# A change to a kernel

A Trainium2 kernel in raw Bass. Each change is traced through the code before it is run; then its result is given, and at the end why.

## The reference

~~~python
import numpy as np
import jax
import jax.numpy as jnp
def _softmax(x, axis=-1):
    return jax.nn.softmax(x, axis=axis)
def _gelu(x):
    return jax.nn.gelu(x, approximate=True)
def _silu(x):
    return jax.nn.silu(x)
def _sigmoid(x):
    return jax.nn.sigmoid(x)
def _layernorm(x, axis=-1, eps=1e-05):
    m = jnp.mean(x, axis=axis, keepdims=True)
    v = jnp.var(x, axis=axis, keepdims=True)
    return (x - m) / jnp.sqrt(v + eps)
def _scatter_add(tgt, idx, src, axis=0):
    return tgt.at[idx].add(src)
def _segment_sum(src, seg, n):
    return jax.ops.segment_sum(src, seg, n)
kernel_name = 'mk_gnn_preln_d2_gnn_r8_c65a3f'
def setup_inputs(seed: int=0):
    np.random.seed(seed)
    _w = jnp.asarray
    def _rec_inputs():
        import jax
        import jax.numpy as jnp
        _gk = jax.random.key(seed)
        x = -0.000202 + 1 * jax.random.normal(jax.random.fold_in(_gk, 1), (12500, 128), jnp.float32)
        _s = jax.random.randint(jax.random.fold_in(_gk, 2), (100000,), 0, 12500, jnp.int32)
        _d = jax.random.randint(jax.random.fold_in(_gk, 3), (100000,), 0, 12500, jnp.int32)
        _loop = jnp.arange(12500, dtype=jnp.int32)
        src = jnp.concatenate([_s, _d, _loop])
        dst = jnp.concatenate([_d, _s, _loop])
        _o = jnp.argsort(dst, stable=True)
        src = src[_o]
        dst = dst[_o]
        edge_attr_128 = -5.16925e-05 + 1.00005 * jax.random.normal(jax.random.fold_in(_gk, 11), (212500, 128), jnp.float32)
        return (x, src, dst, edge_attr_128)
    x, src, dst, edge_attr_128 = _rec_inputs()
    def _L0_gnn_setup():
        import jax, jax.numpy as jnp
        import numpy as np
        N_NODES = 6250
        N_EDGES = 200000
        IN_F = 128
        HEADS = 4
        HEAD_DIM = 32
        NEG_SLOPE = 0.2
        key = jax.random.key(seed)
        k1, k2, k3, k4 = jax.random.split(key, 4)
        x = jax.random.normal(k1, (N_NODES, IN_F), dtype=jnp.float32)
        edge_index = jax.random.randint(k2, (2, N_EDGES), 0, N_NODES, dtype=jnp.int64)
        W = jax.random.normal(k3, (HEADS * HEAD_DIM, IN_F), dtype=jnp.float32) * (1.0 / np.sqrt(IN_F))
        a = jax.random.normal(k4, (HEADS, 2 * HEAD_DIM), dtype=jnp.float32) * (1.0 / np.sqrt(2 * HEAD_DIM))
        return {'x': x, 'edge_index': edge_index, 'W': W, 'a': a}
    _L0_gnn_all = _L0_gnn_setup()
    _L0_gnn_in = {k: v for k, v in _L0_gnn_all.items() if k in ('W', 'a')}
    del _L0_gnn_all
    def _L1_gnn_setup():
        import jax, jax.numpy as jnp
        import numpy as np
        N_NODES = 6250
        N_EDGES = 100000
        HIDDEN = 128
        key = jax.random.key(seed)
        ks = jax.random.split(key, 6)
        h = jax.random.normal(ks[0], (N_NODES, HIDDEN), dtype=jnp.float32)
        edge_indices = jax.random.randint(ks[1], (2, N_EDGES), 0, N_NODES, dtype=jnp.int64)
        edge_attr = jax.random.normal(ks[2], (N_EDGES, HIDDEN), dtype=jnp.float32)
        scale = 1.0 / np.sqrt(3 * HIDDEN)
        W_weight = jax.random.normal(ks[3], (3 * HIDDEN, HIDDEN), dtype=jnp.float32) * scale
        b_weight = jnp.zeros((HIDDEN,), dtype=jnp.float32)
        W_gate = jax.random.normal(ks[4], (3 * HIDDEN, HIDDEN), dtype=jnp.float32) * scale
        b_gate = jnp.zeros((HIDDEN,), dtype=jnp.float32)
        return {'h': h, 'edge_indices': edge_indices, 'edge_attr': edge_attr, 'W_weight': W_weight, 'b_weight': b_weight, 'W_gate': W_gate, 'b_gate': b_gate}
    _L1_gnn_all = _L1_gnn_setup()
    _L1_gnn_in = {k: v for k, v in _L1_gnn_all.items() if k in ('W_weight', 'b_weight', 'W_gate', 'b_gate')}
    del _L1_gnn_all
    return {'x': x, 'src': src, 'dst': dst, 'edge_attr_128': edge_attr_128, 'L0_gnn_W': _L0_gnn_in['W'], 'L0_gnn_a': _L0_gnn_in['a'], 'L1_gnn_W_weight': _L1_gnn_in['W_weight'], 'L1_gnn_b_weight': _L1_gnn_in['b_weight'], 'L1_gnn_W_gate': _L1_gnn_in['W_gate'], 'L1_gnn_b_gate': _L1_gnn_in['b_gate']}
def reference(x, src, dst, edge_attr_128, L0_gnn_W, L0_gnn_a, L1_gnn_W_weight, L1_gnn_b_weight, L1_gnn_W_gate, L1_gnn_b_gate):
    import jax
    import jax.numpy as jnp
    def _L0_gnn_ref(x, edge_index, W, a):
        import jax, jax.numpy as jnp
        import numpy as np
        N_NODES = 6250
        N_EDGES = 200000
        IN_F = 128
        HEADS = 4
        HEAD_DIM = 32
        NEG_SLOPE = 0.2
        N = x.shape[0]
        h = (x @ W.T).reshape(N, HEADS, HEAD_DIM)
        src, dst = (edge_index[0], edge_index[1])
        a_src = a[:, :HEAD_DIM]
        a_dst = a[:, HEAD_DIM:]
        h_src = h[src]
        h_dst = h[dst]
        att = jnp.einsum('ehd,hd->eh', h_src, a_src) + jnp.einsum('ehd,hd->eh', h_dst, a_dst)
        att = jax.nn.leaky_relu(att, negative_slope=NEG_SLOPE)
        msgs = att[..., None] * h_src
        out = jax.ops.segment_sum(msgs, dst, num_segments=N)
        return out.reshape(N, HEADS * HEAD_DIM)
    def _L1_gnn_ref(h, edge_indices, edge_attr, W_weight, b_weight, W_gate, b_gate):
        import jax, jax.numpy as jnp
        import numpy as np
        N_NODES = 6250
        N_EDGES = 100000
        HIDDEN = 128
        row = edge_indices[0]
        col = edge_indices[1]
        edge_input = jnp.concatenate([h[row], h[col], edge_attr], axis=-1)
        messages = jax.nn.relu(edge_input @ W_weight + b_weight)
        gates = jax.nn.sigmoid(edge_input @ W_gate + b_gate)
        messages = messages * gates
        h_new = jax.ops.segment_sum(messages, row, num_segments=h.shape[0])
        return h_new
    edge_index = jnp.stack([src, dst])
    h = jnp.maximum(_layernorm(x, axis=-1), 0.0)
    x = x + _L0_gnn_ref(h, edge_index, L0_gnn_W, L0_gnn_a)
    h = jnp.maximum(_layernorm(x, axis=-1), 0.0)
    x = x + _L1_gnn_ref(h, edge_index, edge_attr_128, L1_gnn_W_weight, L1_gnn_b_weight, L1_gnn_W_gate, L1_gnn_b_gate)
    return x
_drawn_inputs = setup_inputs
def setup_inputs(seed=0):
    import zlib
    import numpy as np
    out = dict(_drawn_inputs(seed))
    spreads = {'L1_gnn_b_weight': (0.0, 0.1), 'L1_gnn_b_gate': (0.0, 0.1)}
    factors = {}
    for name, (base, spread) in spreads.items():
        noise = np.random.default_rng([zlib.crc32(name.encode()), seed]).standard_normal(out[name].shape)
        drawn = base * np.exp(spread * noise) if base else spread * noise
        out[name] = jnp.asarray(drawn.astype(out[name].dtype))
    for name, factor in factors.items():
        out[name] = (out[name] * factor).astype(out[name].dtype)
    return out
~~~

## The kernel

This version passes the check below. Parts that the changes do not touch are left out, as marked.

~~~python
from contextlib import ExitStack
import concourse.bass as bass
from concourse import mybir
P = 128
F = 128
HEADS, HD = 4, 32
J = 8
GE = J * P
U = 4
C = 4
PN = 125
NT = C * PN
TW = F + HEADS
YW = 2 * F + 8
XU = 4
B = 32
NODES_IN_BUCKET = 16
# ... lines 18 to 23 stand in the diff
ACT = mybir.ActivationFunctionType
AX = mybir.AxisListType
F32 = mybir.dt.float32
BF16 = mybir.dt.bfloat16
I32 = mybir.dt.int32
def gnn_kernel(nc, x, src, dst, edge_attr, W, a, W_weight, b_weight, W_gate, b_gate, out):
    N, E = x.shape[0], src.shape[0]
    G = -(-E // (GE * U)) * U
# ... lines 32 to 35 left out
    PADDED = [k for k, (g0, n) in enumerate(CH) if g0 + n > FULL]
    T = N // NT
    WINDOWS = -(-N // P)
# ... lines 39 to 44 stand in the diff
    with ExitStack() as ctx:
        def sb(name, shape, dt=F32):
            return ctx.enter_context(nc.sbuf_tensor(name, shape, dt))
        def sem(name):
            return ctx.enter_context(nc.semaphore(name))
        def sems(name, n):
            return [sem(f"{name}{i}") for i in range(n)]
# ... lines 52 to 55 left out
        x1 = dram("x1", [N + P, F])
        table_a = dram("table_a", [N + P, 2 * F])
        table_b = dram("table_b", [N + P, 2 * F])
        parts = dram("parts", [(G + 1) * GE, YW])
        iota_n = sb("iota_n", [P, P])
# ... lines 61 to 67 stand in the diff
        ident_b = sb("ident_b", [P, P], BF16)
        before_b = sb("before_b", [P, 4, P], BF16)
        before_3 = sb("before_3", [B, 4, B])
        ones = sb("ones", [P, P])
# ... lines 72 to 86 left out
        dstf = sb("dstf", [P, GC, J])
        src_i = sb("src_i", [P, GC, J], I32)
# ... lines 89 to 107 stand in the diff
        digits = sb("digits", [P, 2, J, B], BF16)
        hot = sb("hot", [P, 2, 4, B, J], BF16)
# ... lines 110 to 112 left out
        xt = sb("xt", [P, XU, C, F])
# ... lines 114 to 123 left out
        nodes_w = sb("nodes_w", [P, U, 2 * F])
        ea = sb("ea", [P, U, J * F])
        gat = sb("gat", [P, U, J * TW])
        rows = sb("rows", [P, U, J, YW])
        rel = sb("rel", [P, U, J])
# ... lines 129 to 133 left out
        to_edge = sb("to_edge", [P, 2, GE])
        to_node = sb("to_node", [P, 2, GE])
        msg = sb("msg", [P, 2, GE])
        x1w = sb("x1w", [P, F])
        x1o = sb("x1o", [P, F])
        eat = sb("eat", [P, 2, 4 * P])
        ps = ctx.enter_context(nc.psum_tensor("ps", [P, 8, 512], F32))
# ... lines 141 to 144 left out
        ab = rows[:].rearrange("p s j f -> p s (j f)")[:, :, 0:2 * C * 2 * F].rearrange(
            "p s (h c f) -> p s h c f", h=2, c=C)
# ... lines 147 to 154 stand in the diff
        def prep_real(k, s):
            return ea[:, 2 * k + s, :]
        diag = to_edge[:, 0, 0:4 * P].rearrange("p (c n) -> p c n", c=4)
# ... lines 158 to 161 left out
        prep_tmp = msg[:, 0, :]
        consts, weights, w_ps, w_sb = sem("consts"), sem("weights"), sem("w_ps"), sem("w_sb")
        edges_in = sem("edges_in")
        prep_dve, prep_diag, prep_ps = sem("prep_dve"), sem("prep_diag"), sem("prep_ps")
# ... lines 166 to 168 left out
        counted_up, counted_ps = sem("counted_up"), sem("counted_ps")
# ... lines 170 to 178 left out
        past_waits = sem("past_waits")
        pass_dve = sems("pass_dve", 3)
        pass_go, pass_done = sems("pass_go", 3), sems("pass_done", 3)
# ... lines 182 to 185 left out
        dve0, to_node0 = sem("dve0"), sem("to_node0")
        acc_up, copied0 = sem("acc_up"), sem("copied0")
        x1_in, x1_st = sem("x1_in"), sem("x1_st")
        hot_up, turned_ps, turned_sb = sem("hot_up"), sem("turned_ps"), sem("turned_sb")
        counts_ps = sem("counts_ps")
        run_dve, digits_up = sem("run_dve"), sem("digits_up")
        equal_ps, earlier_up, places_ps, picked_up, pos_up = (
            sem("equal_ps"), sem("earlier_up"), sem("places_ps"), sem("picked_up"), sem("pos_up"))
        ea_in, bw_in = sems("ea_in", U), sems("bw_in", U)
        ea_tp, ea_t, z1_up, part_up = sem("ea_tp"), sem("ea_t"), sem("z1_up"), sem("part_up")
        dve1, sidx_up = sem("dve1"), sem("sidx_up")
# ... lines 197 to 206 stand in the diff
        def node_rows(table, t):
            return table[bass.ds(t * NT, NT), :].rearrange("(p c) f -> p (c f)", c=C)
# ... lines 209 to 212 left out
        def _(sp):
# ... lines 214 to 248 left out
            def window_start(g):
                return sp.value_load(win_i[0:1, bass.ds(g, 1)], min_val=0, max_val=N)
# ... lines 251 to 281 left out
            def load_part(turn, g, s, n):
                sp.wait_ge(z1_up, 4 * (U * turn + s + 1))
                sp.sem_inc(past_waits, 1)
                first = window_start(g)
                sp.dma_start(nodes_w[:, s, :], table_b[bass.ds(first, P), :]).then_inc(bw_in[s], 16)
                load_edges(g, s, n)
            with sp.Fori(0, passes) as w:
                sp.wait_ge(pass_go[1], w + 1)
                sp.sem_inc(past_waits, 1)
                with sp.Fori(0, GU - 1) as i:
                    for s in range(U):
                        load_part(w * GU + i, U * i + s, s, GE)
                for s in range(U):
# ... lines 295 to 305 stand in the diff
                with sp.Fori(0, GU) as i:
# ... lines 307 to 314 stand in the diff
                rows_k = slice(k * (N // 4), (k + 1) * (N // 4))
                sp.dma_start(out[rows_k, :].rearrange("(p c) f -> p (c f)", p=PN),
                             x1[rows_k, :].rearrange("(p c) f -> p (c f)", p=PN)).then_inc(finished, 16)
            sp.wait_ge(finished, 64)
        @block.gpsimd
        def _(pool):
            step = [0]
            def const(ins):
                step[0] += 1
                ins.then_inc(consts, 1)
                pool.wait_ge(consts, step[0])
# ... lines 326 to 331 left out
            const(nc.gpsimd.memset(eps[:], EPS))
            const(nc.gpsimd.memset(less_three[:], -3.0))
            const(nc.gpsimd.iota(iota_n[:], [[1, P]], base=0, channel_multiplier=0,
# ... lines 335 to 341 stand in the diff
            const(nc.gpsimd.iota(dump_k[:], [[P, J]], base=G * GE - MIDDLE, channel_multiplier=1,
                                 allow_small_or_imprecise_dtypes=True))
            const(nc.gpsimd.iota(iota_m[:], [[0, 4], [1, B]], base=0, channel_multiplier=0,
# ... lines 345 to 349 left out
            const(nc.gpsimd.affine_select(out=before_3[:], in_=ones[0:B, :].rearrange("p (r n) -> p r n", r=4),
                                          pattern=[[0, 4], [1, B]], compare_op=ALU.is_gt, fill=0.0, base=0,
                                          channel_multiplier=-1))
# ... lines 353 to 439 left out
            with pool.Fori(0, passes) as w:
                with pool.Fori(0, GU) as i:
                    turn = pool.snap(w * GU + i)
                    for s in range(U):
                        q = U * turn + s
                        pool.wait_ge(sidx_up, q + 1)
                        for j in range(J):
                            if j % 2 == 0:
                                pool.wait_ge(part_up, 4 * q + j // 2 + 5)
                                pool.sem_inc(past_waits, 1)
                            nc.gpsimd.indirect_dma_start(
                                out=parts, out_offset=bass.IndirectOffsetOnAxis(ap=sidx[:, s, j:j + 1], axis=0),
                                in_=rows[:, s, j, :], in_offset=None,
                                bounds_check=(G + 1) * GE - 1, oob_is_err=True,
                            ).then_inc(placed[s], 16)
# ... lines 455 to 461 stand in the diff
                with pool.Fori(0, GU) as i:
# ... lines 463 to 479 stand in the diff
            pe.wait_ge(weights, N_WEIGHT)
            pe.transpose(ps[:, 0, 0:F], w0[:], ident[:])
            pe.matmul(ps[:, 1, 0:2 * HEADS], w0[:], a_diag[:], start=True, stop=True)
            pe.matmul(ps[:, 2, 0:2 * F], ones[0:1, :], bias_row[:], start=True, stop=True).then_inc(w_ps, 1)
            pe.wait_ge(prep_diag, 1)
            for c in range(4):
                mmi = pe.matmul(ps[:, 4 + c // 2, (c % 2) * P:(c % 2) * P + P], ones[:], diag[:, c, :],
                                start=True, stop=True)
            mmi.then_inc(prep_ps, 1)
# ... lines 489 to 500 left out
            with pe.Fori(0, GU) as i:
                for s in range(U):
                    pe.wait_ge(hist_hot, U * i + s + 1)
                    for h in range(2):
                        mmi = pe.matmul(ps[:, 0, 2 * F * h:2 * F * (h + 1)],
# ... lines 506 to 508 left out
                    mmi.then_inc(hist_ps, 1)
            pe.matmul(ps[:, 0, :], zero_b[:, 0:P], zero_b[:, 0:2 * 2 * F], start=False, stop=True).then_inc(hist_ps, 1)
            pe.wait_ge(hist_up, 1)
            for h in range(2):
                mmi = pe.matmul(ps[:, 1, 0:B], same[:, h, :], hist[:, h, :], start=(h == 0), stop=(h == 1))
            mmi.then_inc(total_ps, 1)
            pe.wait_ge(first_up, 1)
# ... lines 516 to 522 stand in the diff
                if layer or not isinstance(t, int) or t > 0:
                    pe.wait_ge(node_ht, n)
                pe.wait_ge(node_xn, n + 1)
                for c in range(C):
                    mmi = pe.transpose(tp[:, c * PN:(c + 1) * PN], xn[0:PN, s, c, :], ident[0:PN, 0:PN])
                mmi.then_inc(node_tp, 1)
# ... lines 529 to 634 left out
            with pe.Fori(0, passes) as w:
                spread_rel(1, w * G + w + 1)
                with pe.Fori(0, GU) as i:
                    turn = pe.snap(w * GU + i)
                    for s in range(U):
# ... lines 640 to 642 left out
                        for h in range(2):
                            pe.wait_ge(ea_t, 2 * q + h + 1)
                            for j in range(4 * h, 4 * h + 4):
                                mmi = pe.transpose(ps[:, 2 + h, (j % 4) * P:(j % 4 + 1) * P],
# ... lines 647 to 650 left out
                        pe.wait_ge(bw_in[s], 16 * (turn + 1))
                        for k in range(4):
# ... lines 653 to 655 left out
                            for j in range(2 * k, 2 * k + 2):
                                z = ps[:, 4 + k, (j % 2) * 2 * F:(j % 2 + 1) * 2 * F]
                                pe.matmul(z, eat[:, j // 4, (j % 4) * P:(j % 4 + 1) * P], w_edge[:],
                                          start=True, stop=False)
# ... lines 660 to 693 stand in the diff
                turn_over(s, q)
                if s >= 3 or not first:
                    sum_rows((s - 3) % U, q - 3)
            with pe.Fori(0, passes2) as w:
                for s in range(U):
                    by_src_step(s, w * G + s, w * GU, True)
                with pe.Fori(0, GU - 1) as i:
                    turn = pe.snap(w * GU + i + 1)
# ... lines 702 to 707 left out
        def _(act):
# ... lines 709 to 715 stand in the diff
            act.sem_inc(part_up, 4)
# ... lines 717 to 783 left out
            with act.Fori(0, passes) as w:
                with act.Fori(0, GU) as i:
                    turn = act.snap(w * GU + i)
                    for s in range(U):
                        q = U * turn + s
                        for h in range(2):
                            act.wait_ge(ea_tp, 2 * q + h + 1)
                            nc.scalar.activation(eat[:, h, :], ps[:, 2 + h, :], ACT.Copy).then_inc(ea_t, 1)
                        act.wait_ge(placed[s], 16 * J * turn + 32)
                        for k in range(4):
                            act.wait_ge(z1_up, 4 * U + 4 * q + k + 1)
# ... lines 795 to 850 stand in the diff
            dve.sem_inc(picked_up, 2)
# ... lines 852 to 861 stand in the diff
            step = [0]
            def link(ins):
                step[0] += 1
                ins.then_inc(prep_dve, 1)
                dve.wait_ge(prep_dve, step[0])
# ... lines 867 to 883 left out
            nc.vector.tensor_copy(w0t[:, 0:F], ps[:, 0, 0:F]).then_inc(w_sb, 1)
# ... lines 885 to 902 stand in the diff
                    for h in range(2):
# ... lines 904 to 948 left out
            while d < B:
                link(nc.vector.tensor_copy(total[:, 3 - at, 0:d], total[:, at, 0:d]))
                link(nc.vector.tensor_tensor(total[:, 3 - at, d:B], total[:, at, d:B], total[:, at, 0:B - d], ALU.add))
                at, d = 3 - at, 2 * d
# ... lines 953 to 960 left out
            for b in range(B):
                link(nc.vector.scalar_tensor_tensor(counted[:, (b + 1) % 2, :], place[0:B, :], total[0:B, 3, b:b + 1],
                                                    counted[:, b % 2, :], ALU.is_ge, ALU.add))
            assert B % 2 == 0
# ... lines 965 to 978 stand in the diff
                for c in range(C):
                    ins = nc.vector.bn_stats(stats[0:PN, s, c, :], xt[0:PN, s, c, :])
                ins.then_inc(node_dve, 1)
                dve.wait_ge(node_dve, 2 * n + 1)
                dve.sem_inc(past_waits, 1)
                for c in range(C):
                    ins = nc.vector.bn_aggr(mv[0:PN, s, c, :], stats[0:PN, s, c, :])
                ins.then_inc(node_var, 1)
# ... lines 987 to 989 left out
                for c in range(C):
                    ins = nc.vector.tensor_scalar(xn[0:PN, s, c, :], xt[0:PN, s, c, :], mv[0:PN, s, c, 0:1],
# ... lines 992 to 1002 left out
            def nodes(layer):
                def step(i, s, last=False):
# ... lines 1005 to 1013 left out
                for s in range(XU):
                    step(T // XU - 1, s, last=s == XU - 1)
# ... lines 1016 to 1026 stand in the diff
                nc.vector.tensor_scalar(rel_b[:], ids, win[:, bass.ds(g, 1)], None, ALU.subtract).then_inc(
                    rel_b_up[phase], 1)
                nc.vector.tensor_scalar(rel[:, s % U, :], ids, win[:, bass.ds(g, 1)], None, ALU.subtract).then_inc(
# ... lines 1030 to 1033 left out
            def by_edge(s, iota):
                return nc.vector.tensor_tensor(to_node[:, s % 2, :].rearrange("p (j n) -> p j n", j=J),
                                               iota.unsqueeze(1).to_broadcast([P, J, P]),
                                               rel[:, s % U, :].unsqueeze(2).to_broadcast([P, J, P]), ALU.is_equal)
# ... lines 1038 to 1044 stand in the diff
                    "p g j -> p (g j)")).then_inc(slot_up, 1)
            def pick(s, q, g):
                nc.vector.tensor_tensor(picked[:], ps[:, 7, J * B:2 * J * B].rearrange("p (j b) -> p j b", j=J),
                                        hot[:, s % 2, 2].rearrange("p b j -> p j b"), ALU.mult).then_inc(picked_up, 1)
                dve.wait_ge(picked_up, q + 3)
                nc.vector.tensor_reduce(pos[:, bass.ds(g, 1), :].rearrange("p g j -> p (g j)"), picked[:], AX.X,
                                        ALU.add).then_inc(pos_up, 1)
# ... lines 1052 to 1094 left out
            with dve.Fori(0, passes) as w:
# ... lines 1096 to 1102 left out
                with dve.Fori(0, GU - 1) as i:
                    turn = dve.snap(w * GU + i + 1)
# ... lines 1105 to 1113 left out
                dve.wait_ge(places_ps, q)
# ... lines 1115 to 1121 stand in the diff
                windows(1, w, w + 1)
                relative(1, dst_of(0), 0, 0)
                dve.wait_ge(spread_up[1], w * G + w + 1)
                by_node(0).then_inc(to_edge_up[1], 1)
                with dve.Fori(0, GU) as i:
                    turn = dve.snap(w * GU + i)
                    for s in range(U):
# ... lines 1129 to 1131 left out
                        at = rel[:, s, :]
# ... lines 1133 to 1139 left out
                        nc.vector.scalar_tensor_tensor(inside[:], at, float(P), above[:], ALU.is_lt,
                                                       ALU.mult).then_inc(dve1, 1)
                        dve.wait_ge(dve1, 4 * q + 3)
                        nc.vector.tensor_tensor(shift[:], shift[:], inside[:], ALU.mult).then_inc(dve1, 1)
                        dve.wait_ge(placed[s], 16 * J * turn + 32)
                        nc.vector.tensor_copy(rows[:, s, :, 2 * F:2 * F + 1].rearrange("p j o -> p (j o)"),
                                              srcf[:, bass.ds(g, 1), :].rearrange("p g j -> p (g j)"))
                        dve.wait_ge(dve1, 4 * q + 4)
                        nc.vector.tensor_tensor(sidx[:, s, :], shift[:], dump[:], ALU.add).then_inc(sidx_up, 1)
# ... lines 1149 to 1160 stand in the diff
                nc.vector.scalar_tensor_tensor(
# ... lines 1162 to 1184 stand in the diff
    import numpy as _np
# ... lines 1186 to 1199 left out
~~~

## The check

Each version is built for the chip and then run in the instruction-level simulator with its race detector on. The run must end, and the outputs must be finite and agree with the reference within bounds. A version can fail by a data race, a semaphore race, a deadlock, NaN or inf, wrong values, a read of memory that it has not written, or a refusal by the build. The simulator fills memory that was never written with NaN and refuses most reads of bytes that still belong to an earlier tile. The race detector takes semaphore waits and drains, with what follows from them, as order. Queue order serves between TensorE's matmuls and transposes, except in the row-tile case below; on another engine it does not order a compute instruction's write after an earlier compute instruction's read, whatever the distance. It also counts as data races, when nothing orders them, two engines on one PSUM bank and 32-partition quadrant, reads included; two matmuls from different row tiles of one tiling mode into one bank and quadrant; and two Pool instructions in which different Q7 cores both read or both write the same 16 partitions, the cores being counted from each operand's start partition. A wait on an engine's compute instruction covers its earlier compute instructions. Most reads of SBUF or PSUM bytes last written under another tensor's name are refused, padding included.

## Change 1, to the kernel above

~~~diff
--- before.py
+++ after.py
@@ -18,6 +18,7 @@
 EPS = 1e-5
 SLOPE = 0.2
 FAR = -8.0
+H = P // 2
 LOW = 512
 MIDDLE = 209 * LOW
 ALU = mybir.AluOpType
@@ -39,6 +40,7 @@
     GU = G // U
     GC = G + U
     TAIL = (G + 1) * GE - E
+    KH = 2 * G + 2
     assert N % NT == 0 and T % XU == 1 and T // XU >= 2
     assert GU >= 2 and FULL >= G - U and len(CH) == 2
     assert PAD_SRC < N + P and PAD_SRC < B * B * NODES_IN_BUCKET and (G + 1) * GE <= 2 * MIDDLE and TAIL % 4 == 0 and TAIL // 4 <= 4 * P and TAIL // 4 % 4 and U == 4
@@ -61,7 +63,7 @@
         iota_p = sb("iota_p", [P, 1])
         iota_b = sb("iota_b", [P, 4, B, J], BF16)
         iota_m = sb("iota_m", [P, 4, B])
-        place = sb("place", [P, 2 * G])
+        place = sb("place", [P, KH])
         dump = sb("dump", [P, J])
         dump_k = sb("dump_k", [P, J])
         ident = sb("ident", [P, P])
@@ -89,19 +91,21 @@
         key = sb("key", [P, GC, 2, J], BF16)
         pos = sb("pos", [P, GC, J])
         ends = sb("ends", [P, 4])
-        base = [sb(f"base{k}", [P, G + 1]) for k in range(2)]
+        base = sb("base", [P, G + 1])
         span = sb("span", [P, G + 1])
         start = sb("start", [P, G + 1])
         span_max = sb("span_max", [P, 2])
         passes_i = sb("passes_i", [P, 2, 3], I32)
         win = sb("win", [P, G + 1])
-        win_s = sb("win_s", [P, U])
         win_i = sb("win_i", [P, G + 1], I32)
         hist = sb("hist", [P, 2, B])
         digit_i = sb("digit_i", [P, 2], I32)
         digit = sb("digit", [P, 3])
         total = sb("total", [P, 6, B])
-        counted = sb("counted", [B, 2, 2 * G])
+        counted = sb("counted", [B, 2, KH])
+        start_src = sb("start_src", [P, KH])
+        win_src = sb("win_src", [P, KH])
+        win_src_i = sb("win_src_i", [P, KH], I32)
         run0 = sb("run0", [P, B], I32)
         run = sb("run", [P, J + 1, B], I32)
         run_parts = sb("run_parts", [P, J, B], I32)
@@ -147,8 +151,9 @@
         flat_gat = gat[:].rearrange("p s f -> p (s f)")
         pre = flat_gat[:, 0:2 * J * 2 * F].rearrange("p (r j f) -> p r j f", r=2, j=J)
         sig = ea[:, 0:2, :].rearrange("p r (j f) -> p r j f", j=J)
-        flat_xt = xt[:].rearrange("p s c f -> p (s c f)")
-        by_src = [to_node[:, 0, :], to_node[:, 1, :], flat_xt[:, 0:GE], flat_xt[:, GE:2 * GE]]
+        by_src = to_node[:].rearrange("p r n -> p (r n)").rearrange("p (s u a n) -> p s u a n", s=U, u=J // 2, a=2)
+        sums = [x1o, x1w]
+        HALVES = ((0, 0), (0, 1), (1, 0), (1, 1))
         def prep_int(k):
             return rows[:, k].rearrange("p j f -> p (j f)")[:, 0:2 * GE].bitcast(I32).rearrange(
                 "p (s e) -> p s e", s=2)
@@ -197,10 +202,10 @@
         placed = sems("placed", U)
         all_placed = sem("all_placed")
         rows_in, aw_in = sems("rows_in", U), sems("aw_in", U)
-        win_up, to_node2, to_edge_ps, to_edge2 = sem("win_up"), sem("to_node2"), sem("to_edge_ps"), sem("to_edge2")
+        rel2_up, to_node2, to_edge_ps, to_edge2 = sem("rel2_up"), sem("to_node2"), sem("to_edge_ps"), sem("to_edge2")
         z2_up, pre_up, acts, m_up = sem("z2_up"), sem("pre_up"), sem("acts"), sem("m_up")
         sum_up, copied2 = sem("sum_up"), sem("copied2")
-        x2_in, x2_st = sem("x2_in"), sem("x2_st")
+        added, sums_added = sem("added"), sem("sums_added")
         finished = sem("finished")
         N_PADS, N_CONST = 1 + 2 * len(PADDED), 32 + 2 * len(PADDED)
         N_WEIGHT = 16 * (1 + 2 * HEADS + 6 + 2)
@@ -295,11 +300,11 @@
                     g = G - U + s
                     load_part(w * GU + GU - 1, g, s, GE if g < FULL else REST if g == FULL else 0)
                 sp.sem_inc(pass_done[1], 1)
-            passes2 = sp.value_load(passes_i[0:1, 1, 2:3], min_val=1, max_val=WINDOWS)
+            passes2 = sp.value_load(passes_i[0:1, 1, 2:3], min_val=1, max_val=2 * WINDOWS)
             sp.wait_ge(all_placed, 1)
             def load_rows(g, s):
-                sp.dma_start(rows[:, s].rearrange("p j f -> p (j f)"), parts[bass.ds(g * GE, GE), :].rearrange(
-                    "(p j) f -> p (j f)", j=J)).then_inc(rows_in[s], 16)
+                sp.dma_start(rows[:, s].rearrange("p (a j) f -> p a (j f)", a=2), parts[bass.ds(g * GE, GE), :].rearrange(
+                    "(a p j) f -> p a (j f)", a=2, j=J // 2)).then_inc(rows_in[s], 16)
             with sp.Fori(0, passes2) as w:
                 sp.wait_ge(pass_go[2], w + 1)
                 sp.sem_inc(past_waits, 1)
@@ -307,8 +312,10 @@
                     for s in range(U):
                         sp.wait_ge(pre_up, 4 * (U * (w * GU + i) + s + 1))
                         load_rows(U * i + s, s)
-                        first = window_start(U * i + s)
-                        sp.dma_start(nodes_w[:, s, :], table_a[bass.ds(first, P), :]).then_inc(aw_in[s], 16)
+                        for side in range(2):
+                            first = sp.value_load(win_src_i[0:1, bass.ds(2 * (U * i + s) + side, 1)], min_val=0, max_val=N)
+                            sp.dma_start(nodes_w[side * H:(side + 1) * H, s, :], table_a[bass.ds(first, H), :]).then_inc(
+                                aw_in[s], 16)
                 sp.sem_inc(pass_done[2], 1)
             sp.wait_ge(pass_done[2], 2 * passes2 + 1)
             for k in range(4):
@@ -335,7 +342,7 @@
                                  allow_small_or_imprecise_dtypes=True))
             const(nc.gpsimd.iota(iota_p[:], [[0, 1]], base=0, channel_multiplier=1,
                                  allow_small_or_imprecise_dtypes=True))
-            const(nc.gpsimd.iota(place[:], [[GE - 1, 2], [GE, G]], base=0, channel_multiplier=0,
+            const(nc.gpsimd.iota(place[:], [[GE // 2, KH]], base=0, channel_multiplier=0,
                                  allow_small_or_imprecise_dtypes=True))
             const(nc.gpsimd.iota(dump[:], [[P, J]], base=G * GE, channel_multiplier=1,
                                  allow_small_or_imprecise_dtypes=True))
@@ -455,7 +462,7 @@
             for s in range(U):
                 pool.wait_ge(placed[s], 16 * J * GU * passes + 32)
             pool.sem_inc(all_placed, 1)
-            passes2 = pool.value_load(passes_i[0:1, 1, 2:3], min_val=1, max_val=WINDOWS)
+            passes2 = pool.value_load(passes_i[0:1, 1, 2:3], min_val=1, max_val=2 * WINDOWS)
             with pool.Fori(0, passes2) as w:
                 pool.wait_ge(pass_go[2], w + 1)
                 pool.sem_inc(past_waits, 1)
@@ -463,17 +470,15 @@
                     turn = pool.snap(w * GU + i)
                     for s in range(U):
                         q = U * turn + s
-                        pool.wait_ge(rows_in[s], 16 * (turn + 1))
-                        pool.wait_ge(sum_up, q + 1)
-                        pool.sem_inc(past_waits, 1)
-                        nc.gpsimd.tensor_copy(win_s[:, s:s + 1], win[:, bass.ds(U * i + s, 1)]).then_inc(win_up, 1)
-                        pool.wait_ge(win_up, q + 1)
-                        pool.sem_inc(past_waits, 1)
-                        for j in range(J):
-                            ins = nc.gpsimd.tensor_scalar(by_src[s][:, j * P:(j + 1) * P], iota_n[:],
-                                                          win_s[:, s:s + 1],
-                                                          rows[:, s, j, 2 * F:2 * F + 1], ALU.add, ALU.is_equal)
-                        ins.then_inc(to_node2, 1)
+                        pool.wait_ge(copied2, 2 * q + 4)
+                        for a in range(2):
+                            pool.sem_inc(past_waits, 1)
+                            first = pool.value_load(win_src_i[0:1, bass.ds(2 * (U * i + s) + a, 1)], min_val=0, max_val=N)
+                            pool.dma_start(x1[bass.ds(first, H), :], sums[s % 2][a * H:(a + 1) * H, :],
+                                           accum_op=ALU.add).then_inc(added, 16)
+                            pool.wait_ge(added, 32 * q + 16 * (a + 1))
+                        pool.sem_inc(sums_added, 1)
+                pool.sem_inc(pass_done[2], 1)
         @block.tensor
         def _(pe):
             pe.wait_ge(consts, N_CONST)
@@ -516,7 +521,7 @@
             pe.matmul(ps[:, 0, 0:1], before_3[:].rearrange("p r n -> p (r n)"), total[0:B, 1, B - 1:B], start=True,
                       stop=True).then_inc(first_ps, 1)
             pe.wait_ge(counted_up, 1)
-            pe.matmul(ps[:, 2, 0:2 * G], ones[0:B, :], counted[:, 1, :], start=True, stop=True).then_inc(counted_ps, 1)
+            pe.matmul(ps[:, 2, 0:KH], ones[0:B, :], counted[:, 1, :], start=True, stop=True).then_inc(counted_ps, 1)
             pe.wait_ge(windows_known, 2)
             def node_turned(layer, t, s):
                 n = t + layer * T
@@ -660,34 +665,35 @@
                                 mmi = pe.matmul(z, to_edge[:, s % 2, j * P:(j + 1) * P], nodes_w[:, s, :],
                                                 start=False, stop=True)
                             mmi.then_inc(z1_up, 1)
-            passes2 = pe.value_load(passes_i[0:1, 1, 2:3], min_val=1, max_val=WINDOWS)
+            passes2 = pe.value_load(passes_i[0:1, 1, 2:3], min_val=1, max_val=2 * WINDOWS)
             def turn_over(s, q):
                 pe.wait_ge(to_node2, q + 1)
-                for h in range(2):
-                    pe.wait_ge(to_edge2, 2 * q + h + 1)
-                    for j in range(4 * h, 4 * h + 4):
-                        mmi = pe.transpose(ps[:, h, (j % 4) * P:(j % 4 + 1) * P],
-                                           by_src[s][:, j * P:(j + 1) * P], ident[:])
-                    mmi.then_inc(to_edge_ps, 1)
+                for u in range(J // 2):
+                    mmi = pe.transpose(ps[:, s % 2, u * P:(u + 1) * P], by_src[:, s, u].rearrange("p a n -> p (a n)"),
+                                       ident[:])
+                mmi.then_inc(to_edge_ps, 1)
             def add_sources(s, q, turn):
-                pe.wait_ge(to_edge2, 2 * q + 4)
-                pe.wait_ge(aw_in[s], 16 * (turn + 1))
-                for k in range(4):
-                    pe.wait_ge(pre_up, 4 * (U - 1) + 4 * q + k + 1)
-                    for j in range(2 * k, 2 * k + 2):
-                        mmi = pe.matmul(ps[:, 4 + k, (j % 2) * 2 * F:(j % 2 + 1) * 2 * F],
-                                        to_edge[:, s % 2, j * P:(j + 1) * P], nodes_w[:, s, :],
-                                        start=True, stop=True)
-                    mmi.then_inc(z2_up, 1)
+                pe.wait_ge(to_edge2, q + 1)
+                pe.wait_ge(aw_in[s], 32 * (turn + 1))
+                for u in range(J // 2):
+                    if u % 2 == 0:
+                        pe.wait_ge(pre_up, 4 * (U - 1) + 4 * q + u + 2)
+                    for a in range(2):
+                        mmi = pe.matmul(ps[:, 4 + 2 * a + u // 2, (u % 2) * 2 * F:(u % 2 + 1) * 2 * F],
+                                        to_edge[a * H:(a + 1) * H, s % 2, u * P:(u + 1) * P],
+                                        nodes_w[a * H:(a + 1) * H, s, :], start=True, stop=True)
+                        if u % 2 == 1:
+                            mmi.then_inc(z2_up, 1)
             def sum_rows(s, q):
-                pe.wait_ge(copied2, q + 2)
-                for j in range(J):
-                    if j % 4 == 0:
-                        pe.wait_ge(m_up, 2 * q + j // 4 + 5)
-                    pe.matmul(ps[:, 2, 0:F], by_src[s][:, j * P:(j + 1) * P],
-                              msg[:, s % 2, j * F:(j + 1) * F], start=(j == 0), stop=False)
-                pe.wait_ge(x2_in, 16 * (q + 1))
-                pe.matmul(ps[:, 2, 0:F], ident[:], x1w[:], start=False, stop=True).then_inc(sum_up, 1)
+                pe.wait_ge(copied2, 2 * q + 2)
+                for u in range(J // 2):
+                    if u % 2 == 0:
+                        pe.wait_ge(m_up, 2 * q + u // 2 + 5)
+                    for a in range(2):
+                        at = (u // 2 * 4 + 2 * a + u % 2) * F
+                        mmi = pe.matmul(ps[a * H:(a + 1) * H, 2 + a, 0:F], by_src[:, s, u, a, :],
+                                        msg[:, s % 2, at:at + F], start=(u == 0), stop=(u == J // 2 - 1))
+                mmi.then_inc(sum_up, 1)
             def by_src_step(s, q, turn, first):
                 if s > 0 or not first:
                     add_sources((s - 1) % U, q - 1, turn if s > 0 else turn - 1)
@@ -709,7 +715,6 @@
             act.sem_inc(copied0, 2)
             act.sem_inc(copied2, 2)
             act.sem_inc(x1_st, 16)
-            act.sem_inc(x2_st, 16)
             act.sem_inc(node_out, 1)
             act.sem_inc(a_second, 2)
             act.sem_inc(ea_t, 2)
@@ -795,56 +800,40 @@
                             nc.scalar.activation(rows[:, s, 2 * k:2 * k + 2, 0:2 * F],
                                                  ps[:, 4 + k, :].rearrange("p (j f) -> p j f", j=2),
                                                  ACT.Copy).then_inc(part_up, 1)
-            passes2 = act.value_load(passes_i[0:1, 1, 2:3], min_val=1, max_val=WINDOWS)
+            passes2 = act.value_load(passes_i[0:1, 1, 2:3], min_val=1, max_val=2 * WINDOWS)
             def evict_edges(s, q):
-                for h in range(2):
-                    act.wait_ge(to_edge_ps, 2 * q + h + 1)
-                    act.wait_ge(z2_up, 4 * q + 4)
-                    nc.scalar.activation(to_edge[:, s % 2, 512 * h:512 * (h + 1)], ps[:, h, :],
-                                         ACT.Copy).then_inc(to_edge2, 1)
+                act.wait_ge(to_edge_ps, q + 1)
+                act.wait_ge(z2_up, 4 * q + 4)
+                nc.scalar.activation(to_edge[:, s % 2, 0:512], ps[:, s % 2, :], ACT.Copy).then_inc(to_edge2, 1)
             def gate(s, q):
                 for h in range(2):
                     act.wait_ge(pre_up, 4 * U + 4 * q + 2 * h + 2)
                     nc.scalar.activation(sig[:, s % 2, 4 * h:4 * h + 4, :], pre[:, s % 2, 4 * h:4 * h + 4, F:2 * F],
                                          ACT.Sigmoid).then_inc(acts, 1)
-            def load_sums(g, q):
-                act.sem_inc(past_waits, 1)
-                first = act.value_load(win_i[0:1, bass.ds(g, 1)], min_val=0, max_val=N)
-                act.wait_ge(x2_st, 16 * (q + 1))
-                act.sem_inc(past_waits, 1)
-                act.dma_start(x1w[:], x1[bass.ds(first, P), :]).then_inc(x2_in, 16)
-                return first
-            def store_sums(q, first):
+            def evict_sums(s, q):
                 act.wait_ge(sum_up, q + 5)
-                nc.scalar.activation(x1o[:], ps[:, 2, 0:F], ACT.Copy).then_inc(copied2, 1)
-                act.wait_ge(copied2, q + 3)
-                act.dma_start(x1[bass.ds(first, P), :], x1o[:]).then_inc(x2_st, 16)
-            def by_src_step(s, q, g, first_turn):
-                summed = s >= 3 or not first_turn
-                if summed:
-                    first = load_sums(g - 3, q - 3)
+                act.wait_ge(sums_added, q + 1)
+                for a in range(2):
+                    nc.scalar.activation(sums[s % 2][a * H:(a + 1) * H, :], ps[a * H:(a + 1) * H, 2 + a, 0:F],
+                                         ACT.Copy).then_inc(copied2, 1)
+            def by_src_step(s, q, first):
                 evict_edges(s, q)
-                if s > 0 or not first_turn:
+                if s > 0 or not first:
                     gate((s - 1) % U, q - 1)
-                if summed:
-                    store_sums(q - 3, first)
+                if s >= 3 or not first:
+                    evict_sums((s - 3) % U, q - 3)
             with act.Fori(0, passes2) as w:
                 act.wait_ge(pass_go[2], w + 1)
                 act.sem_inc(past_waits, 1)
                 for s in range(U):
-                    by_src_step(s, w * G + s, s, True)
+                    by_src_step(s, w * G + s, True)
                 with act.Fori(0, GU - 1) as i:
                     turn = act.snap(w * GU + i + 1)
                     for s in range(U):
-                        by_src_step(s, U * turn + s, U * i + U + s, False)
+                        by_src_step(s, U * turn + s, False)
+                gate(U - 1, w * G + G - 1)
                 for s in range(1, U):
-                    q = w * G + G - U + s
-                    first = load_sums(G - U + s, q)
-                    if s == 1:
-                        gate(U - 1, w * G + G - 1)
-                    store_sums(q, first)
-                act.wait_ge(x2_st, 16 * (w * G + G + 1))
-                act.sem_inc(pass_done[2], 1)
+                    evict_sums(s, w * G + G - U + s)
         @block.vector
         def _(dve):
             dve.sem_inc(expanded, U)
@@ -852,10 +841,10 @@
             dve.sem_inc(digits_up, 1)
             dve.sem_inc(z1_up, 4 * U)
             dve.sem_inc(pre_up, 4 * U)
-            dve.sem_inc(to_edge2, 2)
             dve.sem_inc(z2_up, 8)
             dve.sem_inc(m_up, 4)
             dve.sem_inc(sum_up, 4)
+            dve.sem_inc(sums_added, 2)
             dve.sem_inc(b_second, 2)
             for k in range(3):
                 dve.sem_inc(pass_done[k], 1)
@@ -885,18 +874,18 @@
             nc.vector.tensor_copy(w0t[:, F:TW + HEADS], ps[:, 1, 0:2 * HEADS]).then_inc(w_sb, 1)
             nc.vector.tensor_copy(bias[:], ps[:, 2, 0:2 * F]).then_inc(w_sb, 1)
             dve.wait_ge(prep_ps, 1)
-            def passes_of(k):
-                link(nc.vector.tensor_reduce(span_max[:, k:k + 1], span[:, 0:G], AX.X, ALU.max))
+            def passes_of(k, spans, bits):
+                link(nc.vector.tensor_reduce(span_max[:, k:k + 1], spans, AX.X, ALU.max))
                 link(nc.vector.tensor_copy(passes_i[:, k, 0:1], span_max[:, k:k + 1]))
-                link(nc.vector.tensor_scalar(passes_i[:, k, 1:2], passes_i[:, k, 0:1], 7, None, ALU.arith_shift_right))
+                link(nc.vector.tensor_scalar(passes_i[:, k, 1:2], passes_i[:, k, 0:1], bits, None,
+                                             ALU.arith_shift_right))
                 link(nc.vector.tensor_scalar(passes_i[:, k, 2:3], passes_i[:, k, 1:2], 1.0, None, ALU.add))
                 dve.sem_inc(windows_known, 1)
-            for k in range(2):
-                link(nc.vector.memset(base[k][:, G:G + 1], float(N)))
+            link(nc.vector.memset(base[:, G:G + 1], float(N)))
             for k, (g0, n) in enumerate(CH):
-                link(nc.vector.tensor_copy(base[0][:, g0:g0 + n], ps[:, 4, k * P:k * P + n]))
+                link(nc.vector.tensor_copy(base[:, g0:g0 + n], ps[:, 4, k * P:k * P + n]))
                 link(nc.vector.tensor_copy(span[:, g0:g0 + n], ps[:, 5, k * P:k * P + n]))
-            passes_of(0)
+            passes_of(0, span[:, 0:G], 7)
             for k, (g0, n) in enumerate(CH):
                 for s, to in enumerate((srcf, dstf)):
                     dve.wait_ge(turned, 2 * k + s + 1)
@@ -965,14 +954,14 @@
             link(nc.vector.tensor_copy(counted[:, 1, :], counted[:, 0, :]))
             dve.sem_inc(counted_up, 1)
             dve.wait_ge(counted_ps, 1)
-            link(nc.vector.tensor_scalar(base[1][:, 0:G], ps[:, 2, 0:G], float(NODES_IN_BUCKET), None, ALU.mult))
-            link(nc.vector.tensor_scalar(span[:, 0:G], ps[:, 2, G:2 * G], float(NODES_IN_BUCKET),
-                                         float(NODES_IN_BUCKET - 1), ALU.mult, ALU.add))
-            link(nc.vector.tensor_scalar(span[:, 0:G], span[:, 0:G], float(N - 1), None, ALU.min))
-            link(nc.vector.tensor_tensor(span[:, 0:G], span[:, 0:G], base[1][:, 0:G], ALU.subtract))
-            passes_of(1)
+            link(nc.vector.tensor_scalar(start_src[:], ps[:, 2, 0:KH], float(NODES_IN_BUCKET), None, ALU.mult))
+            spans = prep_tmp[:, 0:2 * G]
+            link(nc.vector.tensor_scalar(spans, start_src[:, 1:2 * G + 1], float(NODES_IN_BUCKET - 1), float(N - 1),
+                                         ALU.add, ALU.min))
+            link(nc.vector.tensor_tensor(spans, spans, start_src[:, 0:2 * G], ALU.subtract))
+            passes_of(1, spans, 6)
             passes = dve.value_load(passes_i[0:1, 0, 2:3], min_val=1, max_val=WINDOWS)
-            passes2 = dve.value_load(passes_i[0:1, 1, 2:3], min_val=1, max_val=WINDOWS)
+            passes2 = dve.value_load(passes_i[0:1, 1, 2:3], min_val=1, max_val=2 * WINDOWS)
             def normalise(layer, t, i, s):
                 n = t + layer * T
                 dve.wait_ge(x_in[s], 16 * (i + slot_rounds(s, layer) + 1))
@@ -1016,11 +1005,12 @@
                 if layer == 1:
                     node_outs(T - 1, T // XU, 0)
             def windows(phase, w, done):
+                to, to_i, at, step = (win_src, win_src_i, start_src, H) if phase == 2 else (win, win_i, start, P)
                 dve.wait_ge(pass_done[phase], done)
-                nc.vector.tensor_scalar(win[:], start[:], float(N), None, ALU.min).then_inc(pass_dve[phase], 1)
+                nc.vector.tensor_scalar(to[:], at[:], float(N), None, ALU.min).then_inc(pass_dve[phase], 1)
                 dve.wait_ge(pass_dve[phase], 3 * w + 1)
-                nc.vector.tensor_copy(win_i[:], win[:]).then_inc(pass_dve[phase], 1)
-                nc.vector.tensor_scalar(start[:], start[:], float(P), None, ALU.add).then_inc(pass_dve[phase], 1)
+                nc.vector.tensor_copy(to_i[:], to[:]).then_inc(pass_dve[phase], 1)
+                nc.vector.tensor_scalar(at[:], at[:], float(step), None, ALU.add).then_inc(pass_dve[phase], 1)
                 dve.wait_ge(pass_dve[phase], 3 * w + 3)
                 dve.sem_inc(pass_go[phase], 1)
             def relative(phase, ids, g, s):
@@ -1038,7 +1028,7 @@
             def dst_of(g):
                 return dstf[:, bass.ds(g, 1), :].rearrange("p g j -> p (g j)")
             nodes(0)
-            link(nc.vector.tensor_copy(start[:], base[0][:]))
+            link(nc.vector.tensor_copy(start[:], base[:]))
             link(nc.vector.tensor_copy(iota_ps, iota_n[:]))
             def next_gather(s, g):
                 nc.vector.tensor_copy(sidx[:, s, :], src_i[:, bass.ds(g, 1), :].rearrange(
@@ -1115,7 +1105,7 @@
                 pick(U - 1, q - 1, G - 1)
                 dve.wait_ge(spread_up[0], (w + 1) * (G + 1))
             nodes(1)
-            link(nc.vector.tensor_copy(start[:], base[0][:]))
+            link(nc.vector.tensor_copy(start[:], base[:]))
             dve.wait_ge(nodes_done, 2)
             link(nc.vector.memset(rows[:, :, :, 2 * F + 1:YW], 0.0))
             with dve.Fori(0, passes) as w:
@@ -1149,12 +1139,26 @@
                         dve.wait_ge(spread_up[1], f + 2)
                         dve.wait_ge(z1_up, 4 * U + 4 * q)
                         by_node(s + 1).then_inc(to_edge_up[1], 1)
-            link(nc.vector.tensor_copy(start[:], base[1][:]))
+            def compare(s, q, g, turn):
+                dve.wait_ge(rows_in[s], 16 * (turn + 1))
+                dve.wait_ge(sum_up, q + 1)
+                nc.vector.tensor_tensor(
+                    rel[:, s, :].rearrange("p (a u) -> p a u", a=2),
+                    rows[:, s, :, 2 * F:2 * F + 1].rearrange("p (a u) o -> p a (u o)", a=2),
+                    win_src[:, bass.ds(2 * g, 2)].unsqueeze(2).to_broadcast([P, 2, J // 2]),
+                    ALU.subtract).then_inc(rel2_up, 1)
+                dve.wait_ge(rel2_up, q + 1)
+                nc.vector.tensor_tensor(
+                    by_src[:, s], iota_n[:, 0:H].unsqueeze(1).unsqueeze(1).to_broadcast([P, J // 2, 2, H]),
+                    rel[:, s, :].rearrange("p (a u) -> p u a", a=2).unsqueeze(3).to_broadcast([P, J // 2, 2, H]),
+                    ALU.is_equal).then_inc(to_node2, 1)
             def add_rows(s, q, k):
+                h, a = HALVES[k]
+                j = J // 2 * a + 2 * h
                 dve.wait_ge(z2_up, 4 * q + k + 9)
                 nc.vector.tensor_tensor(
-                    pre[:, s % 2, 2 * k:2 * k + 2, :], ps[:, 4 + k, :].rearrange("p (j f) -> p j f", j=2),
-                    rows[:, s, 2 * k:2 * k + 2, 0:2 * F], ALU.add).then_inc(pre_up, 1)
+                    pre[:, s % 2, 2 * k:2 * k + 2, :], ps[:, 4 + 2 * a + h, :].rearrange("p (j f) -> p j f", j=2),
+                    rows[:, s, j:j + 2, 0:2 * F], ALU.add).then_inc(pre_up, 1)
             def gated(s, q, h):
                 dve.wait_ge(acts, 2 * q + h + 1)
                 dve.wait_ge(sum_up, q + 3)
@@ -1162,23 +1166,33 @@
                     msg[:, s % 2, 512 * h:512 * (h + 1)].rearrange("p (j f) -> p j f", j=4),
                     pre[:, s % 2, 4 * h:4 * h + 4, 0:F], 0.0, sig[:, s % 2, 4 * h:4 * h + 4, :], ALU.max,
                     ALU.mult).then_inc(m_up, 1)
-            def by_src_step(s, q, first):
-                dve.wait_ge(m_up, 2 * q + 2)
+            def by_src_step(s, q, g, turn, first):
+                compare(s, q, g, turn)
+                last = s > 0 or not first
+                if last:
+                    dve.wait_ge(m_up, 2 * q)
                 for h in range(2):
-                    add_rows(s, q, 2 * h)
-                    add_rows(s, q, 2 * h + 1)
-                    if s > 0 or not first:
-                        gated((s - 1) % U, q - 1, h)
+                    if last:
+                        add_rows((s - 1) % U, q - 1, 2 * h)
+                        add_rows((s - 1) % U, q - 1, 2 * h + 1)
+                    if s > 1 or not first:
+                        gated((s - 2) % U, q - 2, h)
             with dve.Fori(0, passes2) as w:
                 windows(2, w, 2 * w + 1)
                 for s in range(U):
-                    by_src_step(s, w * G + s, True)
+                    by_src_step(s, w * G + s, s, w * GU, True)
                 with dve.Fori(0, GU - 1) as i:
                     turn = dve.snap(w * GU + i + 1)
                     for s in range(U):
-                        by_src_step(s, U * turn + s, False)
+                        by_src_step(s, U * turn + s, U * i + U + s, turn, False)
+                q = w * G + G
+                dve.wait_ge(m_up, 2 * q)
                 for h in range(2):
-                    gated(U - 1, w * G + G - 1, h)
+                    add_rows(U - 1, q - 1, 2 * h)
+                    add_rows(U - 1, q - 1, 2 * h + 1)
+                    gated(U - 2, q - 2, h)
+                for h in range(2):
+                    gated(U - 1, q - 1, h)
 _INS = ["x", "src", "dst", "edge_attr_128", "L0_gnn_W", "L0_gnn_a", "L1_gnn_W_weight", "L1_gnn_b_weight",
         "L1_gnn_W_gate", "L1_gnn_b_gate"]
 def kernel(**inputs):
~~~

### Trace

1. Hunks in order.
   - `H = 64` and `KH = 2*G+2` are added. E = 212500 gives G = 208, GU = 52, KH = 418.
   - `place`, `counted`, `base` and new `start_src`, `win_src`, `win_src_i` change shape; `win_s` is gone.
   - `by_src` becomes a view of `to_node`; `sums = [x1o, x1w]`; `HALVES` is added.
   - Semaphores `rel2_up`, `added`, `sums_added` replace `win_up`, `x2_in`, `x2_st`.
   - SP: half-group layout of `rows`, and two 64-row loads of `nodes_w`.
   - Pool: one-hot work leaves; accumulating DMAs into `x1` arrive.
   - PE: four transposes, row-tiled `add_sources`, column-tiled `sum_rows`.
   - ACT: one eviction per group, `evict_sums`.
   - DVE: `start_src`, `windows`, `compare`, reordered steps and a tail.

2. Do the window starts hold? `place` counts 512k for k = 0..417, at most 213504, exact in fp32. The matmul writes 418 columns, inside bank 2's 512. `start_src[k]` is the first node of the bucket at position 512k. The span for half k is `min(start_src[k+1]+15, N-1) - start_src[k]`, which bounds every real node of the half. The largest is 12499, and 12499 >> 6 = 195, so 196 passes = `2 * WINDOWS`. `spans` takes 416 of 1024 columns of `msg`, every write through `link`. The other users of `prep_tmp` are left out.

3. Does the row layout match the halves? `"(a p j) f -> p a (j f)"` puts position 512a + 4p + u in `rows[p, s, 4a+u]`. Half a of group g uses `win_src[2g+a]`, which both `compare` and the SP load name. Dim 0 of the SBUF side is the partition; later dims stay in the row. `aw_in[s]` gets two increments of 16 per turn and is awaited at `32 * (turn + 1)`, so only a full count passes.

4. Operand forms in `compare`. The subtraction gives [P,2,4] on all sides. The comparison writes `by_src[:, s]` as [P,4,2,64]; `rel` is walked u step 1, a step 4, n step 0. That is three free dims each, all in SBUF starting at partition 0, so no different-quadrant pair. 4·4·2·64 = 2048 elements equals `to_node`.

5. Can `by_src[s]` or `rel[s]` be overwritten early? `sum_up` starts at 4, and `sum_up >= q+1` means `sum_rows(q-4)` is done. That PE instruction follows its transposes and its wait on `to_node2`, hence after the old comparison. For q = 0..3, `rows_in` follows `all_placed`, which follows all `placed`, hence phase-1 PE work. The same chain covers the old uses of `rows` and `nodes_w`, and PE's old reads of `to_edge`.

6. Slot reload by SP: it waits `pre_up >= 4*(q+1)` with 16 preset, so all four `add_rows(q-4)` are complete. They follow `compare(q-4)`, whose read was awaited by `rel2_up`; PE reads of `nodes_w` came before through `z2_up`. Both are covered.

7. Transpose banks. `turn_over(q)` writes bank q%2 and waits only for `to_node2`. Is the eviction of q-2 finished? PE first ran `add_sources(q-1)`, which waits `to_edge2 >= q`, so evictions through q-1 are complete. The preset of 2 on `to_edge2` was dropped, and counts now begin at zero, one per group. At a pass start with w > 0 the previous `add_sources` is in lines 702-707, left out; the last `pass_done[2]` depends on it anyway, and the first `compare` comes after.

8. Row tiles. For a = 0 the operands sit on partitions 0-63, for a = 1 on 64-127. Banks are `4 + 2*a + u//2`: tile 0 has 4, 5; tile 64 has 6, 7. Different row tiles never share a bank, within a group or across groups. Increments come at (u=1,a=0), (1,1), (3,0), (3,1), matching `HALVES`. At q, u=0 needs `pre_up >= 4q+14`: `add_rows(q-1)` k = 0,1, which read banks 4 and 6. At u=2 it needs 4q+16: banks 5 and 7 as well. `z2_up >= 4q+k+9` with preset 8 names the right increment. ACT's `4q+4` means q-2 is finished with `to_edge[s%2]`.

9. Does the value order agree? `pre` slot 2k+v with k = 2h+a holds u = 2h+v of half a. `add_rows` adds `rows` index 4a+2h. `sum_rows` takes msg slot `u//2*4 + 2*a + u%2`, the same number. For u=2, a=1 both give slot 6.

10. `sum_rows` writes M = 64 to partitions 0-63 of bank 2 and 64-127 of bank 3, each started at u=0. Two open groups lie in separate banks, so `first_mm` of one leaves the other's bits alone. K is 128, so there is one row tile. It waits `copied2 >= 2q+2`, i.e. both evictions of q-1. `evict_sums` waits `sum_up >= q+5`, the right group.

11. Reuse of `sums[s%2]`: preset 2 and one increment per group make `sums_added >= q+1` mean the DMAs of q-2 landed. Pool waits `copied2 >= 2q+4`, both halves evicted. Overlapping windows accumulate into one `x1` row; could an addition be lost? Each DMA waits `added` at 32q+16 or 32q+32 before the next, as the Trainium skill's DMA page demands of accumulating DMAs, and it is issued from GpSimd, the required engine. Rows N to N+63 exist in `x1`, and the old code read them.

12. DVE software pipeline. Step q: `compare(q)`, wait `m_up >= 2q`, `add_rows(q-1)`, `gated(q-2)`. With preset 4, 2q means `gated(q-3)` is done, the last reader of that `pre` slot; `acts` covered ACT's read. `gate(q)` follows `pre_up` of `add_rows(q)`, issued after `gated(q-2)`, so `sig` is free. At s=1 of a later pass the preset count is already 2 over the threshold. At the tail q = 208: needs 416, has 4+2·206 = 416. The last `gated(207)` needs `sum_up >= 210`, i.e. `sum_rows(205)`, which waits for `gated(205)` and `evict_sums(204)`; both come before.

13. Cycles at a middle step: `compare(q)` needs `sum_rows(q-4)` of PE step q-1, which needs `gated(q-4)` of DVE step q-2 and `evict_sums(q-5)` of ACT step q-2. ACT step q-2 needs `add_rows(q-3)`, DVE step q-2, which needs the start of PE step q-2. Every dependence goes back; none closes.

14. Pass turn: `windows(2)` waits `pass_done[2] >= 2w+1`; SP and Pool each add one after their `value_load`s, and neither runs ahead of `pass_go[2]`. The final wait `2*passes2+1` includes Pool's landed sums. Local `step` in `windows` does not disturb `link`'s list.

15. Space: three 1672-byte buffers less 836 of `base` adds about 4.1 KiB per partition; the total cannot be formed because declarations are left out.

16. Nothing printed fails. The riskiest access is the read-modify-write of overlapping `x1` windows, closed by `pool.wait_ge(added, 32 * q + 16 * (a + 1))`; next the row-tiled matmuls, closed by the bank index `4 + 2 * a + u // 2`. The forecast is a pass, with residual doubt on space and left-out lines.

Verdict before the run: it passes the check (chance of passing: 82 in 100).

### Result

The version passed the check.

## Why change 1 passed

A near version gave wrong values:

~~~text
output 0 (12500, 128): relative error 2.778e-01 (under 2e-2 is asked for); farthest at (1700, 88): 11.183476448059082 for 28.810476303100586
~~~

From that version to this one:

~~~diff
--- before.py
+++ after.py
@@ -304,6 +304,6 @@
             sp.wait_ge(all_placed, 1)
             def load_rows(g, s):
-                sp.dma_start(rows[:, s].rearrange("p j f -> p (j f)"), parts[bass.ds(g * GE, GE), :].rearrange(
-                    "(p j) f -> p (j f)", j=J)).then_inc(rows_in[s], 16)
+                sp.dma_start(rows[:, s].rearrange("p (a j) f -> p a (j f)", a=2), parts[bass.ds(g * GE, GE), :].rearrange(
+                    "(a p j) f -> p a (j f)", a=2, j=J // 2)).then_inc(rows_in[s], 16)
             with sp.Fori(0, passes2) as w:
                 sp.wait_ge(pass_go[2], w + 1)
~~~

The easiest place to break is the agreement between a row's half and its window. The DMA's `"(a p j) f -> p a (j f)"` puts position 512a + 4p + u of a group in `rows[p, s, 4a+u]`. `compare` subtracts `win_src[2g+a]` from those four slots, `place` counts positions in steps of `GE // 2`, and SP loads 64 table rows from the same start. `parts` is in source order by bucket, so a half's nodes begin at `start_src[2g+a]`, and the passes cover its span.

The near version kept `"(p j) f -> p (j f)"`, which puts position 8p + j in slot j. Slots 4 to 7 on partitions 0 to 63 then hold positions below 512, but are compared with the window that starts at position 512. Windows only move up, so an edge whose source lies below that start has a negative difference in every pass, matches nothing and adds nothing. Up to 256 of a group's 1024 positions are exposed. The message fits lost additions: 11.18 for 28.81, relative error 0.2778. Late positions in slots 0 to 3 may also miss their window; which edges reach row 1700 is not shown.

The deciding rule comes from the code: a row must lie in the half whose window it is compared with. The accumulating DMAs are kept apart by `pool.wait_ge(added, 32 * q + 16 * (a + 1))`.

The trace in hindsight. Step 3 decided it: it derived position 512a + 4p + u in slot 4a + u and tied half a to `win_src[2g+a]`, which is what the near version breaks. Step 2 supplied the span bound, and step 9 the slot order (u=2, a=1 gives 6 on both sides). The counts in steps 5, 6, 8 and 10 to 14 recount correctly. The result settles the doubt about space in step 15 (5016 - 836 = 4180 bytes for the buffers named). Steps 2 and 7 name lines left out, the other users of `prep_tmp` and the PE loop; step 12's tail also rests on the unseen PE tail, without saying so. The simulator pass covers these for the check only; on the chip they are not run.

To carry over. When a group is split into halves with separate windows, compute which sorted position each partition and slot receives from the DMA's rearrangement, and check that it falls in the half whose start it is compared with.
